# Adaptive-norm block with state-based attention and top-2 mixture-of-experts feed-forward

A Trainium2 kernel in raw Bass, and a series of changes to it. Each change is traced through the code, then its result is given.

The kernel runs a series of blocks in which sync, tensor, vector, scalar and Pool, as far as a block uses them, each follow their own program and meet through counted semaphores. In the middle block eight groups of four row tiles pass through attention output, routing and a shared feed-forward, and Pool scatters each token row, with its gate weights, into per-expert regions of `hs`. The vector engine then builds tables of row starts, experts and weight slots, and 256 rows of `prow` are written behind the last used row of each expert region. The expert block walks up to 39 tiles of 256 rows: sync loads rows into `hin`, Pool loads their tails into `meta`, tensor, scalar and vector compute, and Pool accumulates `yb` into `shd` by indirect DMA. The last block normalises `shd`, adds it to `X` and stores the output.

## The inputs

The reference program's inputs, by name, type and shape:

~~~text
L0_attn_x: float32 [1, 4096, 256]
L0_attn_Wq: float32 [256, 256]
L0_attn_bq: float32 [256]
L0_attn_Wk: float32 [2, 256, 256]
L0_attn_bk: float32 [2, 256]
L0_attn_Wv: float32 [2, 256, 256]
L0_attn_bv: float32 [2, 256]
L0_attn_Wo: float32 [256, 256]
L0_attn_bo: float32 [256]
L0_attn_ln_g: float32 [256]
L0_attn_ln_b: float32 [256]
L0_ffn_gate_w: float32 [256, 8]
L0_ffn_bias: float32 [8]
L0_ffn_up_w: float32 [8, 256, 1024]
L0_ffn_up_b: float32 [8, 1024]
L0_ffn_down_w: float32 [8, 1024, 256]
L0_ffn_down_b: float32 [8, 256]
L0_ffn_sw_up: float32 [256, 1024]
L0_ffn_sb_up: float32 [1024]
L0_ffn_sw_down: float32 [1024, 256]
L0_ffn_sb_down: float32 [256]
L0_c: float32 [1, 256]
L0_wmod: float32 [256, 1536]
~~~

## The kernel

This version passes the check below. Parts that the changes do not touch are left out, as marked.

~~~python
from contextlib import ExitStack
import concourse.bass as bass
from concourse import mybir
ALU = mybir.AluOpType
ACT = mybir.ActivationFunctionType
F32 = mybir.dt.float32
F32R = mybir.dt.float32r
BF16 = mybir.dt.bfloat16
U32 = mybir.dt.uint32
I32 = mybir.dt.int32
AX = mybir.AxisListType
P = 128
N, C = 4096, 256
NT = N // P
TG = 4
NG = NT // TG
CK = C // P
HEADS, D = 16, 16
KV = 2
E, TOPK = 8, 2
INNER = 4 * C
MK = INNER // P
TR = 2 * P
REG = N + TR
ET = N * TOPK // TR + E - 1
ETL = ET + 1
META = 16
ROW = C + META
SLOT = 4 * CK * INNER
EPS_LN, EPS = 1e-5, 1e-6
HALF = 512
SRAW = 229312 - 2 * CK * INNER * 4
class Map:
    def __init__(self, nc, start):
        self.nc, self.at = nc, start
# ... lines 36 to 43 left out
def adaln_block(nc, x, Wq, bq, Wk, bk, Wv, bv, Wo, bo, ln_g, ln_b, gate_w, gate_b, up_w, up_b,
# ... lines 45 to 47 left out
    sem = lambda name: ctx.enter_context(nc.semaphore(name))
    x_v = x[0].rearrange("(p t) c -> p t c", t=NT)
    out_v = out[0].rearrange("(p t) c -> p t c", t=NT)
    shd_v = shd[0:N, :].rearrange("(p t) c -> p t c", t=NT)
    waited = sem("waited")
    def wait(eng, semaphore, value):
        eng.wait_ge(semaphore, value)
        if not isinstance(value, int):
            eng.sem_inc(waited, 1)
# ... lines 57 to 64 left out
    RSQRT = 11
# ... lines 66 to 68 left out
    X = keep("X", [P, NT, C], F32)
# ... lines 70 to 137 left out
    XD = 4
    x_in = [sem(f"x_in{q}") for q in range(XD)]
    with ExitStack() as mem, nc.Block() as block:
        ps = [mem.enter_context(nc.psum_tensor(f"set_ps{i}", [P, HALF], F32)) for i in range(8)]
        N_W, N_ROW = 6, 11
        @block.sync
        def _(sp):
            narrow = ctx.enter_context(nc.allow_non_contiguous_dma(reason="short vectors, a channel per partition"))
            sp.dma_start(c_col[:], c.rearrange("a (k p) -> p (a k)", p=P)).then_inc(ld_c, 16)
            with sp.Fori(0, NG // XD) as i:
                for q in range(XD):
                    group = bass.ds((XD * i + q) * TG, TG)
                    sp.dma_start(X[:, group, :], x_v[:, group, :]).then_inc(x_in[q], 16)
                for q in range(XD):
                    wait(sp, x_in[q], 16 * i + 16)
            sp.dma_start(sraw[:, 0], sw_up.rearrange("(k p) n -> p k n", p=P)).then_inc(ld_sh, 16)
            sp.dma_start(sraw[:, 1].rearrange("p k n -> p (k n)").rearrange("p (k n) -> p k n", k=MK),
                         sw_down.rearrange("(k p) n -> p k n", p=P)).then_inc(ld_sh, 16)
# ... lines 156 to 158 left out
            def link(ins):
                step[0] += 1
                ins.then_inc(pool0, 1)
                pool.wait_ge(pool0, step[0])
# ... lines 163 to 203 left out
        def _(act):
            act.dma_start(mw[:], wmod.rearrange("(k p) n -> p k n", p=P)).then_inc(ld_mod, 16)
            act.wait_ge(ld_c, 16)
            nc.scalar.activation(c_act[:], c_col[:], ACT.Silu).then_inc(c_silu, 1)
            for i, w in enumerate((Wq, Wk[0], Wk[1], Wv[0], Wv[1], Wo)):
                act.dma_start(wnat[:, i], w.rearrange("(k p) n -> p k n", p=P)).then_inc(ld_w, 16)
            for dst, src in (
                (bk_row[:], bk.rearrange("k c -> (k c)").partition_broadcast(P)),
                (bv_row[:], bv.rearrange("k c -> (k c)").partition_broadcast(P)),
                (bo_row[:], bo.partition_broadcast(P)), (sbd_row[:], sb_down.partition_broadcast(P)),
                (gb_row[:], gate_b.partition_broadcast(P)),
                (bq_col[:], bq.rearrange("(k p) -> p k", p=P)),
                (lng_col[:], ln_g.rearrange("(k p) -> p k", p=P)),
                (lnb_col[:], ln_b.rearrange("(k p) -> p k", p=P)),
                (sbu[:], sb_up.rearrange("(k p) -> p k", p=P)),
                (gw_raw[:], gate_w.rearrange("(k p) e -> p k e", p=P)),
                (ub_raw[:], up_b.rearrange("e (m p) -> (e m) p", p=P)),
            ):
                act.dma_start(dst, src).then_inc(ld_row, 16)
            act.wait_ge(ub_mm, 1)
            nc.scalar.copy(ubias[:], ps[7][:, 0:E * MK])
            act.wait_ge(wo_ga, 1)
            for k in range(CK):
                nc.scalar.activation(wtmp[:, k], wtmp[:, k], ACT.Identity, bias=zero_c[:], scale=lng_col[:, k:k + 1]
                                     ).then_inc(wo_hi, 1)
            act.wait_ge(wo_hi, CK)
            nc.scalar.copy(wo[:, 0], wtmp[:]).then_inc(wo_hi, 1)
        @block.tensor
        def _(pe):
            pe.wait_ge(c_spread, 1)
            pe.wait_ge(ld_mod, 16)
            for n in range(3):
                for k in range(CK):
                    mm = nc.tensor.matmul(ps[n][:], c_rows[:, k], mw[:, k, n * HALF:(n + 1) * HALF],
                                          start=(k == 0), stop=(k == CK - 1))
                mm.then_inc(mod_mm, 1)
            pe.wait_ge(ld_w, 16 * N_W)
            pe.wait_ge(consts, 1)
            for i in range(6):
                if i >= 3:
                    pe.wait_ge(wt_ok, i - 2)
                for k in range(CK):
                    for o in range(CK):
                        mm = nc.tensor.transpose(ps[3 + i % 3][:, k * C + o * P:k * C + (o + 1) * P],
                                                 wnat[:, i, o, k * P:(k + 1) * P], ident[:])
                mm.then_inc(wt_mm, 1)
            pe.wait_ge(wt_ok, 6)
            for k in range(CK):
                mm = nc.tensor.matmul(ps[6][:, 0:C], lnb_rows[:, k], wtmp[:, k], start=(k == 0), stop=(k == CK - 1))
            mm.then_inc(bo_mm, 1)
            pe.wait_ge(ld_row, 16 * N_ROW)
            nc.tensor.transpose(ps[7][:, 0:E * MK], ub_raw[:], ident[0:E * MK, 0:E * MK]).then_inc(ub_mm, 1)
        @block.vector
        def _(dve):
            step = [0]
            def link(ins):
                step[0] += 1
                ins.then_inc(dve0, 1)
                dve.wait_ge(dve0, step[0])
            dve.wait_ge(c_silu, 1)
            nc.vector.tensor_copy(c_rows[:], c_act[:].unsqueeze(2).broadcast_to([P, CK, P])).then_inc(c_spread, 1)
            def statistics(i):
                for q in range(XD):
# ... lines 267 to 338 left out
    with ExitStack() as mem:
        psG = mem.enter_context(nc.psum_tensor("psG", [P, 4, HALF], F32))
        with ExitStack() as mem1, nc.Block() as block:
            psK = mem1.enter_context(nc.psum_tensor("psK", [P, HALF], F32))
            psQ = mem1.enter_context(nc.psum_tensor("psQ", [P, HALF], F32))
            psT = mem1.enter_context(nc.psum_tensor("psT", [P, 2, HALF], F32))
            @block.vector
            def _(dve):
# ... lines 347 to 379 left out
                def body(g, q, more):
# ... lines 381 to 391 left out
                    STEPS = RSQRT + 3
                    def link(ins):
                        n[0] += 1
                        ins.then_inc(k_inv, 1)
                        dve.wait_ge(k_inv, STEPS * g + n[0])
# ... lines 397 to 436 left out
            def _(pool):
                def split(n):
                    a, k = n // 2, n % 2
                    src = sraw[:, a, k]
                    w = (su[:, :, k], sd[:, :, k * MK // 2:(k + 1) * MK // 2].rearrange("p b m n -> p b (m n)"))[a]
                    if n == 0:
                        pool.wait_ge(ld_sh, 32)
                    nc.gpsimd.tensor_copy(w[:, 0], src).then_inc(sw_hi, 1)
                    pool.wait_ge(sw_hi, n + 1)
                    nc.gpsimd.tensor_tensor(w[:, 1], src, f32(w[:, 0]), ALU.subtract).then_inc(sw_lo, 1)
                for n in range(4):
                    split(n)
            @block.scalar
            def _(act):
                def high(g, q, k):
                    act.wait_ge(tp1, 2 * g + k + 1)
                    nc.scalar.copy(hT[:, q, 0, k], psT[:, k]).then_inc(hi1, 1)
                high(0, 0, 0)
                high(0, 0, 1)
                def body(g, q, more):
# ... lines 457 to 465 left out
                    def query(k):
                        act.wait_ge(q_mm, CK * g + k + 1)
                        nc.scalar.activation(qT[:, k, bass.ds(HALF * g, HALF)], psQ[:], ACT.Silu,
                                             bias=bq_col[:, k:k + 1]).then_inc(q_silu, 1)
                    for t in range(TG):
# ... lines 471 to 537 left out
        GT = s1("GT", [P, 4, CK, P], F32)
        sts = s1("sts", [P, 4, P], F32)
        g_cp, g_tp, g_tc, s_mm, s_dve = [sem(n) for n in ("g_cp", "g_tp", "g_tc", "s_mm", "s_dve")]
        with ExitStack() as mem1, nc.Block() as block:
            psA = mem1.enter_context(nc.psum_tensor("psA", [P, 2, HALF], F32))
            psS = mem1.enter_context(nc.psum_tensor("psS", [P, HALF], F32))
            @block.vector
            def _(dve):
                for j in range(4):
                    nc.vector.tensor_copy(Gs[:, j], psG[:, j, 0:C + 1]).then_inc(g_cp, 1)
                for b in range(2):
                    dve.wait_ge(g_tp, b + 1)
                    nc.vector.tensor_copy(GT[:, 2 * b:2 * b + 2].rearrange("p j k n -> p (j k n)"), psA[:, b]
                                          ).then_inc(g_tc, 1)
                dve.wait_ge(s_mm, 1)
                dve.wait_ge(g_cp, 4)
                for j in range(4):
                    kv, hf = j // 2, j % 2
                    nc.vector.scalar_tensor_tensor(sts[:, j], bv_row[:, kv * C + hf * P:kv * C + hf * P + P],
                                                   Gs[:, j, C:C + 1], psS[:, j * P:(j + 1) * P],
                                                   ALU.mult, ALU.add).then_inc(s_dve, 1)
                dve.wait_ge(s_dve, 4)
                for hf in range(CK):
                    nc.vector.scalar_tensor_tensor(sts[:, hf], sts[:, hf], float(N) ** -KV, sts[:, 2 + hf],
                                                   ALU.mult, ALU.mult).then_inc(s_dve, 1)
                dve.wait_ge(s_dve, 6)
                for hf in range(CK):
                    nc.vector.tensor_tensor(state[:, hf], sts[:, hf], blocks[:], ALU.mult)
            @block.tensor
            def _(pe):
                for j in range(4):
                    pe.wait_ge(g_cp, j + 1)
                    for k in range(CK):
                        at = (j % 2) * C + k * P
                        mm = nc.tensor.transpose(psA[:, j // 2, at:at + P], Gs[:, j, k * P:(k + 1) * P], ident[:])
                    if j % 2:
                        mm.then_inc(g_tp, 1)
                pe.wait_ge(g_tc, 2)
                for j in range(4):
                    kv, hf = j // 2, j % 2
                    for k in range(CK):
                        at = kv * C + hf * P
                        mm = nc.tensor.matmul(psS[:, j * P:(j + 1) * P], GT[:, j, k], wv[:, k, at:at + P],
                                              start=(k == 0), stop=(k == CK - 1))
                mm.then_inc(s_mm, 1)
# ... lines 583 to 592 left out
    lgT = z2[0:E, 0:HALF // C].rearrange("e a c -> e (a c)")
    h2 = b2("h2", [P, 2, TG, ROW], F32)
    h2T = b2("h2T", [P, 2, 2, CK, HALF], F32R)
    gf = b2("gf", [P, 2, HALF], F32)
# ... lines 597 to 615 left out
    ntl = b2("ntl", [P, E], F32)
    used = b2("used", [P, E], F32)
    upto = b2("upto", [P, E, E], F32)
    tsel = b2("tsel", [P, E, E], F32)
    tend = b2("tend", [P, E], F32)
    tbeg = b2("tbeg", [P, E], F32)
    nxt = b2("nxt", [P, E], F32)
    jump = b2("jump", [P, E], F32)
    gecm = b2("gecm", [P, ETL, E], F32)
    gej = b2("gej", [P, ETL, E], F32)
    tcmp = gej[:].rearrange("p j e -> p (j e)")[:, 0:E * NT // 2].rearrange("p (e t) -> p e t", e=E)
    tabf = b2("tabf", [P, 4, ETL], F32)
    pari = b2("pari", [P, ETL], I32)
    padf = b2("padf", [P, E], F32)
    padt = b2("padt", [P, E], I32)
    prow = b2("prow", [P, ROW], F32)
    raw = Map(nc, SRAW)
    raw_up = raw("raw_up", [P, CK, INNER], F32)
    raw_dn = raw("raw_dn", [P, MK, C], F32)
    W = CK * INNER
    slot0, slot1 = Map(nc, q_at), Map(nc, phase)
    wup = [m(f"wup{i}", [P, 2, CK, INNER], F32R) for i, m in enumerate((slot0, slot1))]
    wdn = [m(f"wdn{i}", [P, 2, MK, C], F32R) for i, m in enumerate((slot0, slot1))]
    assert b2.at <= SRAW, (b2.at, SRAW)
    tb_c, tb_d, tb_pool, tab_ok, pad_st, pad_st2, db_in, end_st, up_in, dn_in, w_hi, w_ok = [sem(n) for n in (
        "tb_c", "tb_d", "tb_pool", "tab_ok", "pad_st", "pad_st2", "db_in", "end_st", "up_in", "dn_in", "w_hi", "w_ok")]
    def entry(eng, table, j, most):
        return eng.value_load(table[0:1, bass.ds(j, 1)], min_val=0, max_val=most)
    up_v = up_w.rearrange("e (k p) n -> e p k n", p=P)
    down_v = down_w.rearrange("e (k p) n -> e p k n", p=P)
    def weights(sp, e):
        sp.dma_start(raw_up[:], up_v[bass.ds(e, 1)].rearrange("a p k n -> p (a k) n")).then_inc(up_in, 16)
        sp.dma_start(raw_dn[:], down_v[bass.ds(e, 1)].rearrange("a p k n -> p (a k) n")).then_inc(dn_in, 16)
    def split_hi(act, n, s):
        for i in range(2):
            wait(act, (up_in, dn_in)[i], 16 * n + 16)
            src = (raw_up, raw_dn)[i][:].rearrange("p k n -> p (k n)")
            dst = (wup, wdn)[i][s][:, 0].rearrange("p k n -> p (k n)")
            for h in range(2):
                at = slice(h * W // 2, (h + 1) * W // 2)
                nc.scalar.copy(dst[:, at], src[:, at]).then_inc(w_hi, 1)
    def split_lo(dve, n, s):
        for i in range(2):
            src = (raw_up, raw_dn)[i][:].rearrange("p k n -> p (k n)")
            hi, lo = [(wup, wdn)[i][s][:, a].rearrange("p k n -> p (k n)") for a in range(2)]
            for h in range(2):
                at = slice(h * W // 2, (h + 1) * W // 2)
                dve.wait_ge(w_hi, 4 * n + 2 * i + h + 1)
                ins = nc.vector.tensor_tensor(lo[:, at], src[:, at], f32(hi[:, at]), ALU.subtract)
            ins.then_inc(w_ok, 1)
    names = ("q_pre", "nm_mm", "nm_ev", "rq_ok", "o_mm", "o_ev", "stat2", "self2", "rse2",
             "rstd2", "zo_ok", "tz_mm", "tz_hi", "tz_lo", "xb_ok", "a_mm", "x_ev", "z2_ok", "h2_set", "h2_ok",
             "th_mm", "th_hi", "th_lo", "gt_row", "gt_cp", "gt_mm", "gt_ev", "gt_sc", "rt_dve", "rt_oh", "rt_mm", "pos_ok",
             "scat", "u_mm", "u_g", "u_hi", "u_lo", "d_mm", "sh_ev", "sh_st")
    (q_pre, nm_mm, nm_ev, rq_ok, o_mm, o_ev, stat2, self2, rse2, rstd2, zo_ok, tz_mm, tz_hi,
     tz_lo, xb_ok, a_mm, x_ev, z2_ok, h2_set, h2_ok, th_mm, th_hi, th_lo, gt_row, gt_cp, gt_mm, gt_ev, gt_sc, rt_dve, rt_oh,
     rt_mm, pos_ok, scat, u_mm, u_g, u_hi, u_lo, d_mm, sh_ev, sh_st) = [sem(n) for n in names]
    def staggered(eng, body):
        body(0, 0, True, False)
        body(1, 1, True, True)
        body(2, 0, True, True)
        with eng.Fori(1, NG // 2 - 1) as i:
            body(2 * i + 1, 1, True, True)
            body(2 * i + 2, 0, True, True)
        body(NG - 1, 1, True, True)
        body(NG, 0, False, True)
    PASSES = ((0, 0), (0, 1), (1, 0))
    with ExitStack() as mem, nc.Block() as block:
        psU = mem.enter_context(nc.psum_tensor("psU", [P, 2, HALF], F32))
        psY = mem.enter_context(nc.psum_tensor("psY", [P, 2, HALF], F32))
        psZ = mem.enter_context(nc.psum_tensor("psZ", [P, 2, HALF], F32))
        psO = mem.enter_context(nc.psum_tensor("psO", [P, HALF], F32))
        psM = mem.enter_context(nc.psum_tensor("psM", [P, HALF], F32))
        NORM, GATE, RANK, TOTAL = 0, 64, 96, 128
        @block.tensor
        def _(pe):
            def body(g, q, att_on, ffn_on):
# ... lines 693 to 757 left out
                def rank():
# ... lines 759 to 761 left out
                    for t in range(TG - 1):
                        n = TG - 1 - t
                        nc.tensor.matmul(psM[:, RANK + (t + 1) * E:RANK + TG * E].rearrange("p (t e) -> p t e", e=E),
                                         one_b[:], ohb[:, t:t + 1].broadcast_to([P, n, E]), start=False,
                                         stop=(t == TG - 2), skip_group_check=True)
                    for t in range(TG):
# ... lines 768 to 886 left out
        def _(dve):
            def body(g, q, att_on, ffn_on):
                f, r = g - 1, 1 - q
                def tile(t):
                    return X[:, bass.ds(TG * g + t, 1), :].rearrange("p a c -> p (a c)")
# ... lines 892 to 894 left out
                def norm_inverse():
                    n = [0]
                    STEPS = RSQRT + 3
                    def link(ins):
                        n[0] += 1
                        ins.then_inc(rq_ok, 1)
                        dve.wait_ge(rq_ok, STEPS * g + n[0])
# ... lines 902 to 963 left out
                ROUTE = 20
# ... lines 965 to 984 left out
                def choose():
# ... lines 986 to 993 left out
                    step(nc.vector.scalar_tensor_tensor(wt[:], mx[:, :, 0:TOPK], 0.1,
                                                        dn[:, 1].unsqueeze(2).broadcast_to([P, TG, TOPK]),
                                                        ALU.mult, ALU.mult))
                    if isinstance(f, int) and f == 0:
                        dve.wait_ge(h2_set, 1)
                    for k in range(TOPK):
                        last = nc.vector.tensor_tensor(wd[:, k], oh[:, k], wt[:, :, k:k + 1].broadcast_to([P, TG, E]),
                                                       ALU.mult)
                    step(last)
                    nc.vector.tensor_tensor(h2[:, r, :, C + 1:C + 1 + E], wd[:, 0], wd[:, 1], ALU.add)
                    nc.vector.tensor_copy(h2[:, r, :, C:C + 1].bitcast(U32), idt[:, bass.ds(TG * f, TG)].unsqueeze(2))
                def place():
                    dve.wait_ge(rt_mm, f + 1)
                    step(nc.vector.tensor_tensor(rk[:], psM[:, RANK:RANK + TG * E].rearrange("p (t e) -> p t e", e=E),
                                                 run[:].unsqueeze(1).broadcast_to([P, TG, E]), ALU.add))
                    step(nc.vector.tensor_tensor(rk[:], rk[:], reg_e[:].unsqueeze(1).broadcast_to([P, TG, E]), ALU.add))
                    step(nc.vector.tensor_tensor(run[:], psM[:, TOTAL:TOTAL + E], run[:], ALU.add))
                    for k in range(TOPK):
# ... lines 1012 to 1018 left out
                def shared_read():
# ... lines 1020 to 1022 left out
                    for h in range(2):
                        nc.vector.scalar_tensor_tensor(sh[:, 2 * h:2 * h + 2],
                                                       psY[:, h].rearrange("p (t c) -> p t c", c=C), 0.1,
                                                       sbd_row[:].unsqueeze(1).broadcast_to([P, 2, C]),
                                                       ALU.mult, ALU.add).then_inc(sh_ev, 1)
                tail = not att_on
# ... lines 1029 to 1080 left out
            def link(ins):
                tn[0] += 1
                ins.then_inc(tb_d, 1)
                dve.wait_ge(tb_d, tn[0])
            per_tile = lambda a: a.unsqueeze(1).broadcast_to([P, ETL, a.shape[-1]])
            def table_experts():
                dve.wait_ge(tb_c, 1)
                link(nc.vector.tensor_tensor(padf[:], run[:], reg_e[:], ALU.add))
                nc.vector.tensor_copy(padt[:], padf[:]).then_inc(tab_ok, 1)
                link(nc.vector.tensor_tensor(tcmp, run[:].unsqueeze(2).broadcast_to([P, E, NT // 2]), io_k[:], ALU.is_gt))
                link(nc.vector.tensor_reduce(ntl[:], tcmp, AX.X, ALU.add))
                link(nc.vector.tensor_tensor(tsel[:], upto[:], ntl[:].unsqueeze(1).broadcast_to([P, E, E]), ALU.mult))
                link(nc.vector.tensor_reduce(tend[:], tsel[:], AX.X, ALU.add))
                link(nc.vector.tensor_tensor(gecm[:], io_t[:].unsqueeze(2).broadcast_to([P, ETL, E]), per_tile(tend[:]),
                                             ALU.is_ge))
                last = gecm[:, :, 0:E - 1]
                link(nc.vector.tensor_reduce(tabf[:, 0], last, AX.X, ALU.add))
                nc.vector.tensor_copy(etab[:], tabf[:, 0]).then_inc(tab_ok, 1)
            def table_slots():
                link(nc.vector.tensor_scalar(used[:], run[:], 0.0, None, ALU.is_gt))
                link(nc.vector.tensor_tensor(tbeg[:], tend[:], ntl[:], ALU.subtract))
                link(nc.vector.tensor_tensor(tsel[:], tend[:].unsqueeze(2).broadcast_to([P, E, E]),
                                             tend[:].unsqueeze(1).broadcast_to([P, E, E]), ALU.is_ge))
                link(nc.vector.tensor_reduce(nxt[:], tsel[:], AX.X, ALU.add))
                link(nc.vector.scalar_tensor_tensor(nxt[:], nxt[:], float(E), nxt[:], ALU.is_lt, ALU.mult))
# ... lines 1106 to 1113 left out
            def table_rows():
                last = gecm[:, :, 0:E - 1]
                link(nc.vector.tensor_scalar(jump[:], ntl[:], -float(TR), float(REG), ALU.mult, ALU.add))
                link(nc.vector.tensor_tensor(gej[:, :, 0:E - 1], last, per_tile(jump[:, 0:E - 1]), ALU.mult))
                link(nc.vector.tensor_reduce(tabf[:, 2], gej[:, :, 0:E - 1], AX.X, ALU.add))
                link(nc.vector.scalar_tensor_tensor(tabf[:, 2], io_t[:], float(TR), tabf[:, 2], ALU.mult, ALU.add))
                link(nc.vector.tensor_scalar(tabf[:, 3], gecm[:, :, E - 1], -1.0, 1.0, ALU.mult, ALU.add))
                link(nc.vector.tensor_tensor(tabf[:, 2], tabf[:, 2], tabf[:, 3], ALU.mult))
                nc.vector.tensor_copy(rtab[:], tabf[:, 2])
                link(nc.vector.tensor_tensor(gej[:], io_t[:].unsqueeze(2).broadcast_to([P, ETL, E]), per_tile(tbeg[:]),
                                             ALU.is_equal))
                link(nc.vector.tensor_tensor(gej[:], gej[:], per_tile(nxt[:]), ALU.mult))
                link(nc.vector.tensor_reduce(tabf[:, 0], gej[:], AX.X, ALU.add))
                nc.vector.tensor_copy(ntab[:], tabf[:, 0]).then_inc(tab_ok, 1)
            pf_ok = sem("pf_ok")
            staggered(dve, body)
        @block.gpsimd
        def _(pool):
            def body(g, q, att_on, ffn_on):
# ... lines 1133 to 1138 left out
                def bias(g):
                    xg = X[:, bass.ds(TG * g, TG), :]
                    nc.gpsimd.tensor_tensor(xg, xg, bo_row[:].unsqueeze(1).broadcast_to([P, TG, C]), ALU.add
                                            ).then_inc(xb_ok, 1)
                def scatter():
                    wait(pool, pos_ok, f + 1)
                    for t in range(TG):
                        for k in range(TOPK):
                            nc.gpsimd.indirect_dma_start(
                                out=hs[:, :], out_offset=bass.IndirectOffsetOnAxis(ap=post[:, r, t, k:k + 1], axis=0),
                                in_=h2[:, r, t], in_offset=None).then_inc(scat, 16)
                if att_on:
                    if isinstance(g, int) and g == 0:
                        bias(0)
                    rstd(0)
                    rstd(1)
                if ffn_on:
                    scatter()
                if att_on and not (isinstance(g, int) and g == NG - 1):
                    bias(g + 1)
            nc.gpsimd.memset(h2[:, :, :, C:ROW], 0.0).then_inc(h2_set, 1)
            n = [0]
            def link(ins):
                n[0] += 1
                ins.then_inc(tb_pool, 1)
                wait(pool, tb_pool, n[0])
            link(nc.gpsimd.iota(io_t[:], [[1, ETL]], base=0, channel_multiplier=0,
                                allow_small_or_imprecise_dtypes=True))
            link(nc.gpsimd.iota(io_k[:], [[0, E], [TR, NT // 2]], base=0, channel_multiplier=0,
                                allow_small_or_imprecise_dtypes=True))
            link(nc.gpsimd.memset(upto[:], 1.0))
            link(nc.gpsimd.affine_select(out=upto[:], in_=upto[:], compare_op=ALU.is_ge, fill=0.0, base=0,
                                         pattern=[[1, E], [-1, E]], channel_multiplier=0))
            link(nc.gpsimd.memset(prow[:], 0.0))
            nc.gpsimd.iota(prow[:, C:C + 1].bitcast(U32), [[0, 1]], base=N, channel_multiplier=1).then_inc(tb_c, 1)
            staggered(pool, body)
            pool.wait_ge(tb_c, 1)
            pool.wait_ge(tab_ok, 1)
            for e in range(E // 2, E):
                row = entry(pool, padt, e, E * REG - TR)
                pool.dma_start(hs[bass.ds(row, TR), :].rearrange("(h p) c -> p h c", p=P),
                              prow[:].unsqueeze(1).broadcast_to([P, 2, ROW])).then_inc(pad_st2, 16)
        @block.sync
        def _(sp):
            with sp.Fori(0, NG - 1) as f:
                sp.wait_ge(sh_ev, 2 * f + 2)
                sp.dma_start(shd_v[:, bass.ds(TG * f, TG), :], sh[:]).then_inc(sh_st, 16)
            sp.wait_ge(tab_ok, 2)
            weights(sp, entry(sp, etab, 0, E - 1))
            sp.wait_ge(tb_c, 1)
            sp.wait_ge(tab_ok, 1)
            for e in range(E // 2):
                row = entry(sp, padt, e, E * REG - TR)
                sp.dma_start(hs[bass.ds(row, TR), :].rearrange("(h p) c -> p h c", p=P),
                              prow[:].unsqueeze(1).broadcast_to([P, 2, ROW])).then_inc(pad_st, 16)
            sp.dma_start(shd[N:N + P, :], prow[:, 0:C]).then_inc(end_st, 16)
            sp.wait_ge(sh_st, 16 * NG)
    b3 = Map(nc, after_q)
    dbias = b3("dbias", [P, E, C], F32)
    hin = b3("hin", [P, 2, 2, C], F32)
    meta = b3("meta", [P, 2, 2, META], F32)
    eT = b3("eT", [P, 2, 2, CK, TR], F32R)
    gu = b3("gu", [P, 2, 2, TR], F32)
    gTh = b3("gTh", [P, 2, MK, TR], F32R)
    gTl = b3("gTl", [P, 2, MK, TR], F32R)
    yc = b3("yc", [P, 2, C], F32)
    yb = b3("yb", [P, 2, 2, C], F32)
    names = ("ht_mm", "ht_hi", "ht_lo", "eu_mm", "eu_g", "eu_hi", "eu_lo",
             "ey_mm", "ey_ev", "y_ok", "y_st")
    (ht_mm, ht_hi, ht_lo, eu_mm, eu_g, eu_hi, eu_lo, ey_mm, ey_ev, y_ok,
     y_st) = [sem(n) for n in names]
    h_in = [sem(f"h_in{i}") for i in range(2)]
    m_in = [sem(f"m_in{i}") for i in range(2)]
    MC = MK // 2
    def tiles(eng, body):
        body(0, 0, True, 0)
# ... lines 1215 to 1217 left out
            body(2 * i + 1, 1, True, i)
        body(ET - 1, 0, False, ET // 2)
    def needed(eng, j):
        return eng.If_ne(eng.to_reg(entry(eng, stab, j, 2)), 2)
    assert ET % 2 == 1
    with ExitStack() as mem, nc.Block() as block:
        psU = mem.enter_context(nc.psum_tensor("psUp", [P, MC, HALF], F32))
        psH = mem.enter_context(nc.psum_tensor("psH", [P, HALF], F32))
        psE = mem.enter_context(nc.psum_tensor("psE", [P, 2, HALF], F32))
        @block.sync
        def _(sp):
            def rows(j, u):
                row = entry(sp, rtab, j, E * REG - TR)
                if later(j, 2):
                    wait(sp, ht_mm, j - 1)
                sp.dma_start(hin[:, u], hs[bass.ds(row, TR), 0:C].rearrange("(h p) c -> p h c", p=P)
                             ).then_inc(h_in[u], 16)
            def ahead(j):
                e = entry(sp, ntab, j, E - 1)
                k = entry(sp, ktab, j, E)
                with sp.If_ne(sp.to_reg(e), 0):
                    wait(sp, w_ok, 2 * k + 2)
                    weights(sp, e)
            sp.wait_ge(scat, 16 * TG * TOPK * NG)
            sp.wait_ge(pad_st, 8 * E)
            sp.wait_ge(pad_st2, 8 * E)
            rows(0, 0)
            rows(1, 1)
            sp.dma_start(dbias[:], down_b.partition_broadcast(P)).then_inc(db_in, 16)
            ahead(0)
            with sp.Fori(1, ETL // 2) as i:
                with needed(sp, 2 * i - 2):
                    rows(2 * i, 0)
                ahead(2 * i - 1)
                with needed(sp, 2 * i - 1):
                    rows(2 * i + 1, 1)
                ahead(2 * i)
        @block.tensor
        def _(pe):
            def turn_h(j, u, i):
                pe.wait_ge(h_in[u], 16 * i + 16)
                if later(j, 1):
                    pe.wait_ge(ht_lo, j)
                for k in range(CK):
                    for h in range(2):
                        mm = nc.tensor.transpose(psH[:, k * TR + h * P:k * TR + (h + 1) * P],
                                                 hin[:, u, h, k * P:(k + 1) * P], ident[:])
                mm.then_inc(ht_mm, 1)
            def up(j, u):
                slot = entry(pe, stab, j, 2)
                k_exp = entry(pe, ktab, j, E)
                def free(m):
                    if later(j, 1):
                        pe.wait_ge(eu_g, MK * j - MK + m + 1)
                for s in range(2):
                    with pe.If_eq(pe.to_reg(slot), s):
                        pe.wait_ge(w_ok, 2 * k_exp + 2)
                        pe.wait_ge(ht_lo, j + 1)
                        for c in range(MC):
                            free(2 * c + 1)
                            for m in (2 * c, 2 * c + 1):
                                n = 0
                                for k in range(CK):
                                    for a, b in PASSES:
                                        mm = nc.tensor.matmul(psU[:, c, (m % 2) * TR:(m % 2 + 1) * TR],
                                                              wup[s][:, a, k, m * P:(m + 1) * P], eT[:, u, b, k],
                                                              start=(n == 0), stop=(n == 5))
                                        n += 1
                            mm.then_inc(eu_mm, 1)
            def down(j, u, more, i):
                slot = entry(pe, stab, j, 2)
                for s in range(2):
                    with pe.If_eq(pe.to_reg(slot), s):
# ... lines 1291 to 1295 left out
                        for h in range(2):
                            n = 0
                            for m in range(MK):
                                for a, b in PASSES:
# ... lines 1300 to 1302 left out
                                    n += 1
                        mm.then_inc(ey_mm, 1)
            turn_h(0, 0, 0)
            up(0, 0)
# ... lines 1307 to 1313 left out
        def _(act):
            def ahead(j):
                e = entry(act, ntab, j, E - 1)
                k = entry(act, ktab, j, E)
                with act.If_ne(act.to_reg(e), 0):
                    slot = entry(act, stab, j, 2)
                    if later(j, 1):
                        wait(act, ey_mm, j)
                    for s in range(2):
                        with act.If_eq(act.to_reg(slot), 1 - s):
                            split_hi(act, k + 1, s)
            def high(j, u):
                act.wait_ge(ht_mm, j + 1)
                nc.scalar.copy(eT[:, u, 0].rearrange("p k n -> p (k n)"), psH[:]).then_inc(ht_hi, 1)
            def gelu(j, u):
                e = entry(act, etab, j, E - 1)
                with needed(act, j):
                    chunks(j, u, e)
            def chunks(j, u, e):
                for c in range(MC):
                    wait(act, eu_mm, MC * j + c + 1)
                    if later(j, 1) or c >= 2:
                        wait(act, eu_lo, MC * j + c - 1)
                    for m in range(2):
                        nc.scalar.activation(gu[:, c % 2, m], psU[:, c, m * TR:(m + 1) * TR], ACT.Gelu,
                                             bias=ubias[:, bass.ds(e * MK + 2 * c + m, 1)]).then_inc(eu_g, 1)
                    act.wait_ge(eu_g, MK * j + 2 * c + 2)
                    if later(j, 2):
                        act.wait_ge(ey_mm, j - 1)
                    nc.scalar.copy(gTh[:, u, 2 * c:2 * c + 2], gu[:, c % 2]).then_inc(eu_hi, 1)
            def body(j, u, more, i):
                with needed(act, j):
                    ahead(j)
                    if more:
                        gelu(j + 1, 1 - u)
                        high(j + 2, u)
            high(0, 0)
            gelu(0, 0)
            high(1, 1)
            tiles(act, body)
        @block.vector
        def _(dve):
            def ahead(j):
                e = entry(dve, ntab, j, E - 1)
                k = entry(dve, ktab, j, E)
                with dve.If_ne(dve.to_reg(e), 0):
                    slot = entry(dve, stab, j, 2)
                    for s in range(2):
                        with dve.If_eq(dve.to_reg(slot), 1 - s):
                            split_lo(dve, k + 1, s)
            def low(j, u):
                dve.wait_ge(ht_hi, j + 1)
                nc.vector.tensor_tensor(eT[:, u, 1].rearrange("p k n -> p (k n)"), psH[:],
                                        f32(eT[:, u, 0].rearrange("p k n -> p (k n)")), ALU.subtract).then_inc(ht_lo, 1)
            def low_g(j, u):
                with needed(dve, j):
                    for c in range(MC):
                        dve.wait_ge(eu_hi, MC * j + c + 1)
                        nc.vector.tensor_tensor(gTl[:, u, 2 * c:2 * c + 2], gu[:, c % 2],
                                                f32(gTh[:, u, 2 * c:2 * c + 2]), ALU.subtract).then_inc(eu_lo, 1)
            def result(j, u, i):
                e = entry(dve, etab, j, E - 1)
                wait(dve, ey_mm, j + 1)
                if later(j, 1):
                    wait(dve, y_ok, j)
                nc.vector.tensor_tensor(yc[:], psE[:, u].rearrange("p (h c) -> p h c", c=C),
                                        dbias[:, bass.ds(e, 1), :].broadcast_to([P, 2, C]), ALU.add).then_inc(ey_ev, 1)
                wait(dve, ey_ev, j + 1)
                wait(dve, m_in[u], 16 * i + 16)
                nc.vector.tensor_tensor(yb[:, u], yc[:],
                                        meta[:, u, :, bass.ds(e + 1, 1)].broadcast_to([P, 2, C]), ALU.mult
                                        ).then_inc(y_ok, 1)
            def body(j, u, more, i):
                with needed(dve, j):
                    ahead(j)
                    if more:
                        low_g(j + 1, 1 - u)
                        low(j + 2, u)
                    result(j, u, i)
            low(0, 0)
            low_g(0, 0)
            low(1, 1)
            dve.wait_ge(db_in, 16)
            tiles(dve, body)
        @block.gpsimd
        def _(pool):
            def tails(j, u):
                row = entry(pool, rtab, j, E * REG - TR)
                with needed(pool, j):
                    pool.dma_start(meta[:, u], hs[bass.ds(row, TR), C:ROW].rearrange("(h p) c -> p h c", p=P)
                                   ).then_inc(m_in[u], 16)
            def body(j, u, more, i):
                with needed(pool, j):
                    add(j, u)
                    if more:
                        tails(j + 2, u)
            def add(j, u):
                wait(pool, y_ok, j + 1)
                for h in range(2):
                    nc.gpsimd.indirect_dma_start(
                        out=shd[:, :], out_offset=bass.IndirectOffsetOnAxis(ap=meta[:, u, h, 0:1].bitcast(U32), axis=0),
                        in_=yb[:, u, h], in_offset=None, compute_op=ALU.add).then_inc(y_st, 16)
                    wait(pool, y_st, 16 * (2 * j + h + 1))
            pool.wait_ge(scat, 16 * TG * TOPK * NG)
            pool.wait_ge(pad_st, 8 * E)
            pool.wait_ge(pad_st2, 8 * E)
            pool.wait_ge(end_st, 16)
            tails(0, 0)
            tails(1, 1)
            tiles(pool, body)
    b4 = Map(nc, phase)
    acc = b4("acc", [P, NT, C], F32)
    top = b4("top", [P, 2, TG], F32)
    QD = 4
    f_s, f_o = [[sem(f"{n}{i}") for i in range(QD)] for n in ("f_s", "f_o")]
    f_c, f_a, f_ok = [sem(n) for n in ("f_c", "f_a", "f_ok")]
    def groups4(eng, body):
        for q in range(QD):
            body(q, q, 0)
        with eng.Fori(1, NG // QD) as i:
            for q in range(QD):
                body(QD * i + q, q, i)
    with nc.Block() as block:
        @block.sync
        def _(sp):
            def body(g, q, i):
                if later(i, 1):
                    sp.wait_ge(f_s[q], 16 * i)
                sp.dma_start(acc[:, bass.ds(TG * g, TG)], shd_v[:, bass.ds(TG * g, TG), :]).then_inc(f_s[q], 16)
            groups4(sp, body)
        @block.gpsimd
        def _(pool):
            def body(g, q, i):
                wait(pool, f_a, TG * g + TG)
                xg = X[:, bass.ds(TG * g, TG), :]
                nc.gpsimd.tensor_tensor(xg, xg, acc[:, bass.ds(TG * g, TG), :], ALU.add).then_inc(f_ok, 1)
            groups4(pool, body)
        @block.scalar
        def _(act):
            def body(g, q, i):
                if later(i, 1):
                    act.wait_ge(f_o[q], 16 * i)
                act.wait_ge(f_ok, g + 1)
                act.dma_start(out_v[:, bass.ds(TG * g, TG), :], X[:, bass.ds(TG * g, TG), :]).then_inc(f_o[q], 16)
            groups4(act, body)
            for q in range(QD):
                act.wait_ge(f_o[q], 16 * (NG // QD))
        @block.vector
        def _(dve):
            def body(g, q, i):
                n = [0]
                STEPS = 3
                def link(ins):
                    n[0] += 1
                    ins.then_inc(f_c, 1)
                    dve.wait_ge(f_c, STEPS * g + n[0])
                dve.wait_ge(f_s[q], 16 * i + 16)
                link(nc.vector.tensor_reduce(top[:, 0], acc[:, bass.ds(TG * g, TG), :], AX.X, ALU.max,
                                             apply_absolute_value=True))
                link(nc.vector.tensor_scalar(top[:, 0], top[:, 0], EPS, None, ALU.add))
                link(nc.vector.reciprocal(top[:, 1], top[:, 0]))
                for t in range(TG):
                    row = acc[:, bass.ds(TG * g + t, 1), :].rearrange("p a c -> p (a c)")
                    nc.vector.scalar_tensor_tensor(row, row, top[:, 1, t:t + 1], gate_fb[:], ALU.mult, ALU.mult
                                                   ).then_inc(f_a, 1)
            groups4(dve, body)
    ctx.close()
_INS = ["L0_attn_x", "L0_attn_Wq", "L0_attn_bq", "L0_attn_Wk", "L0_attn_bk", "L0_attn_Wv", "L0_attn_bv",
# ... lines 1482 to 1484 left out
def kernel(**inputs):
# ... lines 1486 to 1490 left out
    for name in _INS:
        a = _np.ascontiguousarray(inputs[name])
        arrays[f"in_{name}"] = a
        args.append(nc.dram_tensor(f"in_{name}", a.shape, F32, kind="ExternalInput").ap())
    scratch = [nc.dram_tensor("expert_in", (E * REG, ROW), F32, kind="Internal").ap(),
               nc.dram_tensor("ffn_out", (N + P, C), F32, kind="Internal").ap()]
    out = nc.dram_tensor("out", (1, N, C), F32, kind="ExternalOutput").ap()
# ... lines 1498 to 1501 left out
~~~

## The check

Each version is built for the chip and then run in the instruction-level simulator with its race detector on. The run must end, and the outputs must be finite and agree with the reference within bounds. A version can fail by a data race (a PSUM bank conflict among them), a semaphore race, a deadlock, NaN or inf, wrong values, a read of memory that it has not written, or a refusal by the build. The simulator fills memory that was never written with NaN and refuses most reads of bytes that still belong to an earlier tile.

## Change 1, to the kernel above

~~~diff
--- before.py
+++ after.py
@@ -1239,8 +1239,7 @@
                     wait(sp, w_ok, 2 * k + 2)
                     weights(sp, e)
             sp.wait_ge(scat, 16 * TG * TOPK * NG)
-            sp.wait_ge(pad_st, 8 * E)
-            sp.wait_ge(pad_st2, 8 * E)
+            sp.wait_ge(pad_st, 16 * E)
             rows(0, 0)
             rows(1, 1)
             sp.dma_start(dbias[:], down_b.partition_broadcast(P)).then_inc(db_in, 16)
~~~

The sync engine's two waits before `rows(0, 0)`, on `pad_st` and `pad_st2` at `8 * E` each, become one wait on `pad_st` at `16 * E`; the padding loops are unchanged. Two things are to be checked: whether the padding rows that Pool writes have landed in `hs` before `rows` reads them, and whether the increments of `pad_st` add up to `16 * E`.

Pool's loop covers `e` from 4 to 7 and counts 4 × 16 = 64 on `pad_st2`. Before `rows(0, 0)` sync now waits on `scat` and `pad_st`, and neither counts those four writes. Sync's reads of padding rows of experts 4 to 7 would no longer follow a wait of its own on `pad_st2`. These reads lie behind the wait at the second place.

`pad_st` is raised by sync's loop over `range(E // 2)`: four DMAs of 16, together 64. The new wait asks for `16 * E`, which is 128. Those four DMAs stand in the preceding block of the same engine, so sync has no padding write left to issue and stops 64 short.

`rows(0, 0)` is then never issued and `h_in[0]` stays 0, while tensor's `turn_h(0, 0, 0)` needs 16. `ht_mm` stays 0, and scalar's `high(0, 0)` needs 1. `ht_hi` stays 0, and vector's `low(0, 0)` needs 1. Pool passes its own waits at 64, issues both `tails`, and in `add` for tile 0 needs `y_ok` at 1, which `result` raises only behind `low(0, 0)`. All five engines stand still.

Verdict: it deadlocks.

Result: the version deadlocked.

~~~text
DeadlockException: Deadlock detected!
simulate(): machine quiescent with 15 timeline(s) still parked — deadlock:
  The program has branches, so an instruction said to be still to come may never run.
  Core 0: SP is stuck at I-6309 (TensorLoad, kernel.py:643): pad_st (Sem151) is 64 and must be >= 128. Everything found on this core that adds to it has run; SP I-6275 (DMACopy, kernel.py:1192) is the last in program order.
  Core 0: DVE is stuck at I-9001 (TensorTensor, kernel.py:1365): ht_hi (Sem201) is 0 and must be >= 1. ACT I-7999 (TensorCopy, kernel.py:1326) would add 1, but ACT is stuck at it; 5 more instructions would add to it.
[cut]
~~~

## Change 2, to the kernel above

~~~diff
--- before.py
+++ after.py
@@ -1379,7 +1379,6 @@
                 nc.vector.tensor_tensor(yc[:], psE[:, u].rearrange("p (h c) -> p h c", c=C),
                                         dbias[:, bass.ds(e, 1), :].broadcast_to([P, 2, C]), ALU.add).then_inc(ey_ev, 1)
                 wait(dve, ey_ev, j + 1)
-                wait(dve, m_in[u], 16 * i + 16)
                 nc.vector.tensor_tensor(yb[:, u], yc[:],
                                         meta[:, u, :, bass.ds(e + 1, 1)].broadcast_to([P, 2, C]), ALU.mult
                                         ).then_inc(y_ok, 1)
~~~

The vector engine's wait on `m_in[u]` is removed from `result`, between the wait on `ey_ev` and the multiply that writes `yb[:, u]`. Two things are to be checked: whether the DMA issued by `tails` into `meta[:, u]` is complete before that multiply reads it, and whether Pool's `add` takes its row offsets from `meta[:, u, h, 0:1]` only after the same DMA has landed.

Pool's `tails(j, u)` issues the DMA that writes `meta[:, u]` and adds 16 to `m_in[u]`. The vector engine's multiply in `result` reads `meta[:, u, :, bass.ds(e + 1, 1)]`. What remains in `result` in front of that multiply is `ey_mm` at `j + 1`, for later tiles `y_ok` at `j`, and `ey_ev` at `j + 1`. `ey_mm` counts matmul groups of `down`, `ey_ev` counts vector's own add into `yc`, and `y_ok` counts vector's own earlier multiplies.

None of the three is the increment of the `meta` DMA. For tile 0, `tails(0, 0)` is on Pool's queue while `hin` arrives on sync's queue and feeds tensor. The multiply can start with `m_in[0]` at 0, so it reads `meta[:, 0]` unordered with the write: a data race.

Pool's `add` waits for `y_ok` at `j + 1` and then takes offsets from `meta[:, u, h, 0:1]`. That count used to carry the `m_in[u]` wait with it and no longer does, so the offsets are a second unordered read. It comes after the first, because the multiply itself raises `y_ok`.

Verdict: it fails with a data race.

Result: the version failed with a data race.

~~~text
RaceCondition: Single-core race (core 0)
READ(meta_6296) without proper synchronization with prior op WRITE(meta_6296) that updates m_in0 to 16, but this READ only waited on m_in0 >= 0. The prior op is SDMA packets on SWDGE queue 0 (qPoolDynamic) engines 0,1,2,3,4,5,6,7,8,9,10,11,12,13,14,15 (#68 on engine 0).
Prior Instruction I-9808 :  PL DMACopy out=[dt.float32@meta_6296_set:[[64, 128], [16, 2], [1, 16]], R64[Pool_bcreg0_lo:Pool_bcreg0_hi]] in=[dt.float32@expert_in_set:R[Pool_tmp_9806][[272, 128], [34816, 2], [1, 16]], R64[Pool_bcreg0_lo:Pool_bcreg0_hi]] queue=qPoolDynamic mode=Copy oob_is_err=True cce_op=AluOpType.bypass single_packet=False ant_dge_precooked=False  update:S[m_in0]+=16
[cut]
~~~

## Change 3, to the kernel above

~~~diff
--- before.py
+++ after.py
@@ -637,8 +637,8 @@
     wup = [m(f"wup{i}", [P, 2, CK, INNER], F32R) for i, m in enumerate((slot0, slot1))]
     wdn = [m(f"wdn{i}", [P, 2, MK, C], F32R) for i, m in enumerate((slot0, slot1))]
     assert b2.at <= SRAW, (b2.at, SRAW)
-    tb_c, tb_d, tb_pool, tab_ok, pad_st, pad_st2, db_in, end_st, up_in, dn_in, w_hi, w_ok = [sem(n) for n in (
-        "tb_c", "tb_d", "tb_pool", "tab_ok", "pad_st", "pad_st2", "db_in", "end_st", "up_in", "dn_in", "w_hi", "w_ok")]
+    tb_c, tb_d, tb_pool, tab_ok, pad_st, db_in, end_st, up_in, dn_in, w_hi, w_ok = [sem(n) for n in (
+        "tb_c", "tb_d", "tb_pool", "tab_ok", "pad_st", "db_in", "end_st", "up_in", "dn_in", "w_hi", "w_ok")]
     def entry(eng, table, j, most):
         return eng.value_load(table[0:1, bass.ds(j, 1)], min_val=0, max_val=most)
     up_v = up_w.rearrange("e (k p) n -> e p k n", p=P)
@@ -1172,12 +1172,6 @@
             link(nc.gpsimd.memset(prow[:], 0.0))
             nc.gpsimd.iota(prow[:, C:C + 1].bitcast(U32), [[0, 1]], base=N, channel_multiplier=1).then_inc(tb_c, 1)
             staggered(pool, body)
-            pool.wait_ge(tb_c, 1)
-            pool.wait_ge(tab_ok, 1)
-            for e in range(E // 2, E):
-                row = entry(pool, padt, e, E * REG - TR)
-                pool.dma_start(hs[bass.ds(row, TR), :].rearrange("(h p) c -> p h c", p=P),
-                              prow[:].unsqueeze(1).broadcast_to([P, 2, ROW])).then_inc(pad_st2, 16)
         @block.sync
         def _(sp):
             with sp.Fori(0, NG - 1) as f:
@@ -1187,7 +1181,7 @@
             weights(sp, entry(sp, etab, 0, E - 1))
             sp.wait_ge(tb_c, 1)
             sp.wait_ge(tab_ok, 1)
-            for e in range(E // 2):
+            for e in range(E):
                 row = entry(sp, padt, e, E * REG - TR)
                 sp.dma_start(hs[bass.ds(row, TR), :].rearrange("(h p) c -> p h c", p=P),
                               prow[:].unsqueeze(1).broadcast_to([P, 2, ROW])).then_inc(pad_st, 16)
@@ -1239,8 +1233,7 @@
                     wait(sp, w_ok, 2 * k + 2)
                     weights(sp, e)
             sp.wait_ge(scat, 16 * TG * TOPK * NG)
-            sp.wait_ge(pad_st, 8 * E)
-            sp.wait_ge(pad_st2, 8 * E)
+            sp.wait_ge(pad_st, 16 * E)
             rows(0, 0)
             rows(1, 1)
             sp.dma_start(dbias[:], down_b.partition_broadcast(P)).then_inc(db_in, 16)
@@ -1415,8 +1408,7 @@
                         in_=yb[:, u, h], in_offset=None, compute_op=ALU.add).then_inc(y_st, 16)
                     wait(pool, y_st, 16 * (2 * j + h + 1))
             pool.wait_ge(scat, 16 * TG * TOPK * NG)
-            pool.wait_ge(pad_st, 8 * E)
-            pool.wait_ge(pad_st2, 8 * E)
+            pool.wait_ge(pad_st, 16 * E)
             pool.wait_ge(end_st, 16)
             tails(0, 0)
             tails(1, 1)
~~~

All `E` padding writes now come from the sync engine and count on `pad_st`; Pool's padding loop and `pad_st2` are removed, and both readers of `hs` wait for `pad_st` at `16 * E`. Two things are to be checked: whether `pad_st` at `16 * E` covers every padding row that `rows` and `tails` read, and whether `prow` and `padt` are complete before sync uses them.

Sync's loop runs over `range(E)` and issues 8 DMAs with `.then_inc(pad_st, 16)`, a total of 128. `16 * E` is also 128, so the wait passes only after every engine's share of every write is in. Each write puts 256 rows at `padt[e]`, which is `run` plus `reg_e`, the end of that expert's scattered rows. A tile is `TR` = 256 rows, so its unfilled part lies inside those rows. `rows` on sync and `tails` on Pool both follow this wait and the one on `scat` at 1024, so both parts of a tile have landed.

`prow` is cleared by `link(nc.gpsimd.memset(prow[:], 0.0))`, and `link` holds Pool until that is complete. The `iota` behind it fills column `C` and raises `tb_c`; sync waits for `tb_c` at 1. `padt` is written by vector's copy, the first increment of `tab_ok` in `table_experts`; sync waits for `tab_ok` at 2 and again at 1 before its loop. Both sources are complete when `entry(sp, padt, e, E * REG - TR)` and the DMA use them, and sync needs no padding work from Pool.

Verdict: it passes the check.

Result: the version passed the check.

## Change 4, on top of change 3

~~~diff
--- before.py
+++ after.py
@@ -637,8 +637,8 @@
     wup = [m(f"wup{i}", [P, 2, CK, INNER], F32R) for i, m in enumerate((slot0, slot1))]
     wdn = [m(f"wdn{i}", [P, 2, MK, C], F32R) for i, m in enumerate((slot0, slot1))]
     assert b2.at <= SRAW, (b2.at, SRAW)
-    tb_c, tb_d, tb_pool, tab_ok, pad_st, db_in, end_st, up_in, dn_in, w_hi, w_ok = [sem(n) for n in (
-        "tb_c", "tb_d", "tb_pool", "tab_ok", "pad_st", "db_in", "end_st", "up_in", "dn_in", "w_hi", "w_ok")]
+    tb_c, tb_d, tb_pool, tab_ok, pad_st, pad_st2, db_in, end_st, up_in, dn_in, w_hi, w_ok = [sem(n) for n in (
+        "tb_c", "tb_d", "tb_pool", "tab_ok", "pad_st", "pad_st2", "db_in", "end_st", "up_in", "dn_in", "w_hi", "w_ok")]
     def entry(eng, table, j, most):
         return eng.value_load(table[0:1, bass.ds(j, 1)], min_val=0, max_val=most)
     up_v = up_w.rearrange("e (k p) n -> e p k n", p=P)
@@ -1366,13 +1366,13 @@
                                                 f32(gTh[:, u, 2 * c:2 * c + 2]), ALU.subtract).then_inc(eu_lo, 1)
             def result(j, u, i):
                 e = entry(dve, etab, j, E - 1)
-                wait(dve, ey_mm, j + 1)
                 if later(j, 1):
                     wait(dve, y_ok, j)
+                wait(dve, m_in[u], 16 * i + 16)
+                wait(dve, ey_mm, j + 1)
                 nc.vector.tensor_tensor(yc[:], psE[:, u].rearrange("p (h c) -> p h c", c=C),
                                         dbias[:, bass.ds(e, 1), :].broadcast_to([P, 2, C]), ALU.add).then_inc(ey_ev, 1)
                 wait(dve, ey_ev, j + 1)
-                wait(dve, m_in[u], 16 * i + 16)
                 nc.vector.tensor_tensor(yb[:, u], yc[:],
                                         meta[:, u, :, bass.ds(e + 1, 1)].broadcast_to([P, 2, C]), ALU.mult
                                         ).then_inc(y_ok, 1)
~~~

A semaphore `pad_st2` is declared again without a user, and `result` now waits on `y_ok`, then `m_in[u]`, then `ey_mm` before its first `tensor_tensor`. Two things are to be checked: whether `m_in[u]` can reach `16 * i + 16` without anything that `result` issues for tile `j`, and whether the reads of `psE[:, u]` and `meta[:, u]` both follow waits that cover their writers.

`tails(0, 0)` and `tails(1, 1)` are issued by Pool ahead of `tiles(pool, body)`. Each later `tails(j + 2, u)` stands in Pool's `body` behind `add(j, u)`, which needs `y_ok` at `j + 1`. So the tails DMA of tile `j` rests on `result` of tile `j - 2`, which vector has left by then. Tile `j` = 2i + u is the (i + 1)-th DMA on its semaphore, and 16 × (i + 1) equals `16 * i + 16`; tile 38 with i = 19 needs 320. `m_in[u]` therefore arrives without `result` for tile `j`. `pad_st2` has no waiter in this diff, and `rows` and `tails` keep `pad_st` at 128, fed by 8 × 16.

The add that reads `psE[:, u]` comes directly behind `ey_mm` at `j + 1`, raised by the last matmul of `down` for that tile. The multiply that reads `meta[:, u]` comes behind both that add and the `m_in[u]` wait. Between them nothing rewrites `meta[:, u]`: `tails(j + 2, u)` stands behind `add(j, u)`, whose `y_ok` this multiply raises. `yc` is still overwritten only after `y_ok` at `j`. Every read follows its writer.

Verdict: it passes the check.

Result: the version passed the check.

## Change 5, to the kernel above

~~~diff
--- before.py
+++ after.py
@@ -1373,9 +1373,10 @@
                                                 f32(gTh[:, u, 2 * c:2 * c + 2]), ALU.subtract).then_inc(eu_lo, 1)
             def result(j, u, i):
                 e = entry(dve, etab, j, E - 1)
-                wait(dve, ey_mm, j + 1)
                 if later(j, 1):
                     wait(dve, y_ok, j)
+                wait(dve, m_in[u], 16 * i + 16)
+                wait(dve, ey_mm, j + 1)
                 nc.vector.tensor_tensor(yc[:], psE[:, u].rearrange("p (h c) -> p h c", c=C),
                                         dbias[:, bass.ds(e, 1), :].broadcast_to([P, 2, C]), ALU.add).then_inc(ey_ev, 1)
                 wait(dve, ey_ev, j + 1)
~~~

In `result` the wait on `ey_mm` moves behind the one on `y_ok`, and an additional wait on `m_in[u]` is placed between them; the later `m_in[u]` wait stays. Two things are to be checked: whether `psE[:, u]` is still read only after the matmuls counted by `ey_mm`, and whether the `m_in[u]` increment for tile `j` is independent of `result` for that tile.

`down` ends a tile with `mm.then_inc(ey_mm, 1)`, one increment per tile. In `result` the wait on `ey_mm` at `j + 1` is now the last line before the `tensor_tensor` that reads `psE[:, u]` into `yc`. Waits on other semaphores in front of it let no instruction slip past, so `psE[:, u]` is read behind the matmuls of tile `j`. The `y_ok` wait still precedes the overwrite of `yc`, which the previous tile's multiply reads.

The `meta` DMA of tile `j` is issued by Pool: for tiles 0 and 1 before its loop, afterwards as `tails(j + 2, u)` in the `body` of two tiles earlier. That `body` waits through `add` for `y_ok` of the earlier tile and for `y_st` of Pool's own DMAs, and vector raised that `y_ok` before entering `result` for tile `j`. Pool's waits before the loop are `pad_st` and `pad_st2` at 64, each fed by four DMAs of 16, plus `scat` and `end_st`.

So the new `m_in[u]` wait is met without `result` of tile `j`. The one kept below asks for the same `16 * i + 16`, already reached, and passes at once.

Verdict: it passes the check.

Result: the version passed the check.
